# A change to a kernel

A Trainium2 kernel in raw Bass. Each change is traced through the code before it is run; then its result is given, and at the end why.

## The inputs

From the reference program:

~~~python
kernel_name = 'mk_decoder_postln_d1_seqx_r2_754a04'
~~~

The reference program's inputs, by name, type and shape:

~~~text
x: float32 [4, 2048, 512]
ctx_1024: float32 [4, 154, 512]
fside_1x16xSxS2_0: float32 [1, 16, 2048, 154]
L0_attn_Wq: float32 [512, 512]
L0_attn_Wk: float32 [512, 512]
L0_attn_fc1_w: float32 [16, 1]
L0_attn_fc1_b: float32 [16]
L0_attn_fc2_w: float32 [512, 16]
L0_attn_fc2_b: float32 [512]
L0_xattn_w_out: float32 [512, 512]
L0_ffn_W_in: float32 [512, 2048]
L0_ffn_b_in: float32 [2048]
L0_ffn_W_out: float32 [2048, 512]
L0_ffn_b_out: float32 [512]
~~~

## The kernel

This version passes the check below. Parts that the changes do not touch are left out, as marked.

~~~python
import numpy as np
import concourse.bass as bass
from concourse import mybir
from collections import namedtuple
from contextlib import ExitStack
F32 = mybir.dt.float32
F16 = mybir.dt.float16
BF16 = mybir.dt.bfloat16
ALU = mybir.AluOpType
ACT = mybir.ActivationFunctionType
AX = mybir.AxisListType
RMAX = bass.bass_isa.ReduceOp.max
P = 128
BATCH, SEQ, DIM = 4, 2048, 512
KEYS = 154
HEADS = 16
HD = DIM // HEADS
INNER = 16
FF = 2048
KC = DIM // P
BLK = 512
# ... lines 22 to 25 left out
GROUPS = HEADS // 4
VW = HD + 1
STACK = 3 * HD + 1
SelfAttentionDone = namedtuple("SelfAttentionDone", "x1_out ks_out kb_out proj_done raw_ready rope_ready exp_done "
                               "hT_ready y_ready scores_ready a_ready blocks jobs pieces last")
def self_attention_stage(nc, x_rows, x_cols, wq_cols, wk_cols, fc1_w, fc1_b, fc2_stack, fc2_select,
                         rope_cos, rope_sin, causal_bias, identity, key_stack, key_blocks, ks_dram, kb_dram, x1_rows, bias_rows, b_rows, rows_in,
                         block, sems):
    BLOCKS = SEQ // BLK
# ... lines 35 to 39 left out
    JOBS = 2 * KC
    BF16_MAX = (2.0 - 2.0 ** -7) * 2.0 ** 127
    with ExitStack() as ctx:
        def sb(name, shape, dt):
            return ctx.enter_context(nc.sbuf_tensor(name, shape, dt))
        def sem(name):
            return sems.enter_context(nc.semaphore(name))
        w_hi = sb("w_hi", [P, 2, KC, DIM], F16)
        w_lo = sb("w_lo", [P, 2, KC, DIM], F16)
        cos_sb = sb("cos_sb", [P, 2, SEQ], BF16)
        sin_sb = sb("sin_sb", [P, 2, SEQ], BF16)
        xc = sb("xc", [P, 2, KC, BLK], F32)
        x_hi = sb("x_hi", [P, 2, KC, BLK], F16)
        x_lo = sb("x_lo", [P, 2, KC, BLK], F16)
        raw = sb("raw", [P, 2, KC, BLK], BF16)
        rope_t = sb("rope_t", [P, 4, 2, BLK], BF16)
        mask_sb = sb("mask_sb", [P, P], BF16)
        ident_bf = sb("ident_bf", [P, P], BF16)
        ident_f = sb("ident_f", [P, P], F32)
# ... lines 59 to 65 left out
        minus_half = sb("minus_half", [P, 4], F32)
        kT = sb("kT", [P, KC, SEQ], BF16)
        qT = sb("qT", [P, 2, KC, BLK], BF16)
# ... lines 69 to 73 left out
        hT = sb("hT", [FC2_ROWS, BLK], BF16)
# ... lines 75 to 82 left out
        kb_stage = sb("kb_stage", [P, 4 * KEYS], F32)
        ks16 = sb("ks16", [STACK, 4 * KPAD], F16)
        kb16 = sb("kb16", [P, 4 * KEYS], F16)
        spacer = sb("spacer1", [P, 1], F32)
        x1 = sb("x1", [P, 2, 4, DIM], F32)
        w_stage = x1
        ps_proj = [ctx.enter_context(nc.psum_tensor(f"ps_proj{i}", [P, BLK], F32)) for i in range(2)]
# ... lines 90 to 112 left out
        rope_ready = sem("rope_ready")
# ... lines 114 to 119 left out
        a_ready = sem("a_ready")
        xs_ready = sem("xs_ready")
        y_ready = sem("y_ready")
# ... lines 123 to 144 left out
        def over_steps(eng, step):
# ... lines 146 to 157 left out
        def _(sp):
            sp.dma_start(w_stage[:, 0], wk_cols.rearrange("(c p) o -> p c o", p=P)).then_inc(weights_in[0], 16)
            sp.dma_start(xc[:, 0], x_cols[0, :, 0:BLK].rearrange("(c p) t -> p c t", p=P)).then_inc(xc_in[0], 16)
            sp.dma_start(w_stage[:, 1], wq_cols.rearrange("(c p) o -> p c o", p=P)).then_inc(weights_in[1], 16)
            sp.dma_start(xc[:, 1], x_cols[0, :, BLK:2 * BLK].rearrange("(c p) t -> p c t", p=P)).then_inc(xc_in[1], 16)
            def step(b, j):
                if inside(*at(b, j, 2)) and not (isinstance(b, int) and b < 0):
                    nb, nj = at(b, j, 2)
                    sp.wait_ge(x_lo_ready, b * BLOCKS + j + 1)
                    sp.dma_start(xc[:, nj % 2], x_cols[bass.ds(nb, 1), :, nj * BLK:(nj + 1) * BLK].rearrange(
# ... lines 168 to 177 left out
        def _(pool):
            pool.memset(minus_half[:], -0.5).then_inc(consts_set, 1)
            pool.dma_start(ident_f[:], identity).then_inc(consts_in, 16)
# ... lines 181 to 188 left out
            def root_and_store(b, j):
# ... lines 190 to 193 left out
                pool.tensor_tensor(stats[:, 3, :], var[:], minus_half[:], ALU.pow).then_inc(rstd_ready, 1)
                pool.wait_ge(x1_ready, 4 * (n + 1))
                pool.dma_start(x1_rows[bass.ds(b, 1), j * BLK:(j + 1) * BLK, :].rearrange("b (t p) d -> p (b t) d", p=P),
                               x1[:, j % 2]).then_inc(x1_out[j % 2], 16)
            def load_keys(b, j):
# ... lines 199 to 202 left out
                pool.dma_start(kb_stage[:], key_blocks[bass.ds(b, 1), :, j * 4 * KEYS:(j + 1) * 4 * KEYS].rearrange(
                    "b r k -> r (b k)")).then_inc(keys_in, 16)
            def split_keys(b, j):
# ... lines 206 to 212 left out
                pool.tensor_tensor(spacer[:], minus_half[:, 0:1], minus_half[:, 0:1], ALU.mult)
# ... lines 214 to 216 left out
                pool.tensor_tensor(ks16[HD:2 * HD, :], ks_stage[HD:2 * HD, :], ks16[HD:2 * HD, :],
# ... lines 218 to 221 left out
                pool.dma_start(kb_dram[bass.ds(b, 1), :, j * 4 * KEYS:(j + 1) * 4 * KEYS].rearrange(
                    "b r k -> r (b k)"), kb16[:]).then_inc(kb_out, 16)
                load_keys(*at(b, j, 1))
            def load_rows(b, j):
                if isinstance(b, int) and b == BATCH - 1:
                    pool.dma_start(b_rows[:, j], bias_rows[:, j * P:(j + 1) * P, :].rearrange("h p k -> p h k")).then_inc(
# ... lines 228 to 240 left out
        def _(act):
            def evacuate(b, j, job):
# ... lines 243 to 246 left out
                if job % KC == 0 and counts(n * 2 + job // KC):
                    act.wait_ge(rope_ready, n * 2 + job // KC - 1)
                act.activation(raw[:, job // KC, job % KC, :], ps_proj[job % 2][:], ACT.Copy,
# ... lines 250 to 262 left out
            def attn_relu(b, j):
# ... lines 264 to 269 left out
                act.activation(hT[:, :], ps_h16[0:FC2_ROWS, 0:BLK], ACT.Copy).then_inc(hT_ready, 1)
# ... lines 271 to 281 left out
            def scale_rows(b, j):
# ... lines 283 to 288 left out
                act.activation(xs[:], xr[:, j % 2], ACT.Copy, scale=YSCALE).then_inc(xs_ready, 1)
            def step(b, j):
                for o in range(KC):
# ... lines 292 to 301 left out
                for o in range(KC):
                    evacuate(*at(b, j, 1), KC + o)
# ... lines 304 to 319 left out
        def _(dve):
# ... lines 321 to 340 left out
            def rope_parts(b, j, m):
# ... lines 342 to 344 left out
                cos_b, sin_b = (t[:, :, j * BLK:(j + 1) * BLK] for t in (cos_sb, sin_sb))
                x_1, x_2 = raw[:, m, 0:2, :], raw[:, m, 2:4, :]
                dve.wait_ge(raw_ready, n * JOBS + KC * (m + 1))
# ... lines 348 to 353 left out
            def rope_sums(b, j, m):
# ... lines 355 to 357 left out
                if m == 0:
                    dst = kT[:, :, j * BLK:(j + 1) * BLK]
# ... lines 360 to 453 left out
            dve.tensor_copy(ident_bf[:], ident_f[:]).then_inc(operands_ready, 1)
# ... lines 455 to 492 left out
        def _(pe):
            def project(b, j, m, o):
# ... lines 495 to 497 left out
                job = m * KC + o
# ... lines 499 to 504 left out
                terms = [(w, x_, c) for w, x_ in ((w_hi, x_hi), (w_lo, x_hi), (w_hi, x_lo)) for c in range(KC)]
# ... lines 506 to 509 left out
            def scores(b, j, lo, hi):
# ... lines 511 to 514 left out
                for s, (i, k0, w) in [(s, piece) for s, piece in enumerate(PIECES) if piece[0] // 4 == j][lo:hi]:
                    if counts(b * NPIECE + s - 1):
                        pe.wait_ge(exp_done, b * NPIECE + s - 1)
                    for h in range(0, w, BLK):
                        wh = min(BLK, w - h)
                        out = ps_s[s % 2][:, h:h + wh]
                        for c in range(KC):
                            if c == KC - 1 and k0 + h + wh == (i + 1) * P:
                                pe.matmul(ps_s[s % 2][:, h + wh - P:h + wh], ident_bf[:], mask_sb[:],
                                          start=False, stop=False)
                            mm = pe.matmul(out, qT[:, j % 2, c, (i % 4) * P:(i % 4 + 1) * P],
                                           kT[:, c, k0 + h:k0 + h + wh], start=(c == 0), stop=(c == KC - 1))
# ... lines 527 to 547 left out
            def step(b, j):
                for o in range(KC):
                    project(*at(b, j, 1), 0, o)
                    if o == 0:
                        transpose_pre(*at(b, j, -1))
                    else:
                        second_layer(*at(b, j, -1), o - 1)
                if isinstance(b, int) and b * BLOCKS + j == 0:
                    pe.wait_ge(consts_in, 6 * 16)
                    pe.wait_ge(operands_ready, 1)
                scores(b, j, 0, 1)
                second_layer(*at(b, j, -1), 3)
                scores(b, j, 1, NPIECE)
                for o in range(KC):
                    project(*at(b, j, 1), 1, o)
            over_steps(pe, step)
            step(*END)
            last["transpose_pre"] = lambda: transpose_pre(*END)
            last["second_layer"] = lambda t: second_layer(*END, t)
    return SelfAttentionDone(x1_out=x1_out, ks_out=ks_out, kb_out=kb_out, proj_done=proj_done, raw_ready=raw_ready,
# ... lines 568 to 574 stand in the diff
                          w_out, identity, x2_rows, rows_in, block, done, sems, shared):
    UNITS = BATCH * SEQ // BLK
    BLOCKS = SEQ // BLK
    SCALE = float(HD) ** -0.5
    WSCALE = 64.0
    with ExitStack() as ctx:
        def sb(name, shape, dt):
            return ctx.enter_context(nc.sbuf_tensor(name, shape, dt))
        def sem(name):
# ... lines 584 to 620 stand in the diff
        ps_w = ctx.enter_context(nc.psum_tensor("ps_w", [P, 512], F32))
        ps_t = ctx.enter_context(nc.psum_tensor("ps_t", [P, 512], F32))
        ps_t16 = ps_t[:, :].bitcast(F16)
        x2_out = pair("x2_out")
        consts_in = sem("consts_in2")
        wo_in = sem("wo_in")
        half_set = sem("half_set")
        ident_ready = sem("ident_ready")
        x1_in = pair("x1_in")
        xres_in = pair("xres_in")
        kb_in = pair("kbt_in")
        ks_in = pair("kst_in")
        v_in = pair("v_in")
        bt_in = [sem(f"bt_in{g}") for g in range(GROUPS)]
        q16_ready = sem("q16_ready")
        high_ready = sem("q_high_ready")
        low_ready = sem("q_low_ready")
# ... lines 638 to 644 stand in the diff
        pv_done = sem("pv_done")
        rsum_ready = sem("rsum_ready")
        comb_ready = sem("comb_ready")
        comb_high = sem("comb_high")
        comb_split = sem("comb_split")
        wo_ready = sem("wo_ready")
        ct_done = sem("ct_done")
        ct_ready = sem("ct_ready")
        w_done = sem("w_done")
        y_ready = sem("y_ready2")
        bn_ready = sem("bn_ready")
        mv_ready = sem("mv_ready")
        vare_ready = sem("vare_ready")
        rstd_ready = sem("rstd_ready2")
        x2_ready = sem("x2_ready")
        amax_part = sem("amax_part")
        QUARTERS = 4 * UNITS
        TAIL = QUARTERS - 4
        def at(n, i, off):
            return n + (i + off) // 4, (i + off) % 4
        def inside(n, i):
            return not isinstance(n, int) or 0 <= 4 * n + i < QUARTERS
        LEAD = -8
        def over_quarters(lo, hi, quarter):
            for q in range(lo, hi):
                quarter(q // 4, q % 4, (q // 4) % 2)
        def over_spans(lo, hi, quarter):
            for q in range(lo, hi):
                quarter(q // 16, q // 4 % 4, q % 4)
# ... lines 674 to 679 stand in the diff
            return isinstance(n, int) and n == UNITS - 1
        rest = {}
        @block.sync
        def _(sp):
            def turn_heads(s, b, t):
                if not inside(4 * s + b, t):
                    return
                tile = 4 * (4 * s + b) + t
                sp.wait_ge(q16_ready, tile + 1)
                if tile >= 2:
                    sp.wait_ge(mx_done, 8 * (tile - 1))
                sp.dma_start_transpose(q_heads[:, t % 2].rearrange("p (c r) -> p c r", r=P),
                                       q16[:, t % 2]).then_inc(qT_in[t % 2], 16)
            def turn_stack(s, b, t):
                n = 4 * s + b
                if not inside(n, t):
                    return
                tile = 4 * n + t
                sp.wait_ge(mx_ready, 8 * (tile + 1))
                sp.wait_ge(high_ready, tile + 1)
                sp.wait_ge(low_ready, tile + 1)
# ... lines 701 to 707 stand in the diff
                tile = 4 * (4 * s + b) + t
                sp.wait_ge(done.x1_out[s % 2], 16 * (2 * b + s // 2 + 1))
                if not (isinstance(s, int) and tile < 2):
                    sp.wait_ge(high_ready, tile - 1)
                    sp.wait_ge(low_ready, tile - 1)
                sp.dma_start(x1t[:, t % 2], x1_rows[b].rearrange("(s t p) d -> s t p d", t=4, p=P)[
                    bass.ds(s, 1), t].rearrange("s p d -> p (s d)")).then_inc(x1_in[t % 2], 16)
            def load_residual(s, b, t):
                if not inside(4 * s + b, t):
                    return
                tile = 4 * (4 * s + b) + t
                if not (isinstance(s, int) and tile < 2):
                    sp.wait_ge(y_ready, tile - 1)
                sp.dma_start(xres[:, t % 2], x1_rows[b].rearrange("(n p) d -> n p d", p=P)[
                    bass.ds(4 * s + t, 1)].rearrange("n p d -> p (n d)")).then_inc(xres_in[t % 2], 16)
            def load_bias(s, g):
                sp.dma_start(bt_main[:, g], bias_main[4 * g:4 * g + 4].rearrange("h k (s t) -> k h s t", t=BLK)[
                    :, :, bass.ds(s, 1), :].rearrange("k h s t -> k h (s t)")).then_inc(bt_in[g], 16)
                sp.dma_start(bt_tail[:, g], bias_tail[g].rearrange("k (s t) -> k s t", t=BLK)[
# ... lines 727 to 729 left out
            def load_ks(b, e):
                rows = ks_dram[b].rearrange("r (h k) -> r h k", h=HEADS)
                sp.dma_start(ks[0:3 * HD, e], rows[0:3 * HD]).then_inc(ks_in[e], 16)
                sp.dma_start(ks[3 * HD:STACK, e], rows[3 * HD:STACK]).then_inc(ks_in[e], 16)
# ... lines 734 to 738 left out
            sp.dma_start(ident_f[:], identity).then_inc(consts_in, 16)
# ... lines 740 to 745 left out
            def quarter(s, b, i):
# ... lines 747 to 785 left out
                if not first(n) and b == 0 and i == 0:
                    sp.wait_ge(biased, 20 * n)
                    load_bias(s, GROUPS - 1)
            for q in range(-8, TAIL):
                quarter(q // 16, q // 4 % 4, q % 4)
            rest["sp"] = lambda q: quarter(q // 16, q // 4 % 4, q % 4)
        @block.gpsimd
        def _(pool):
            pool.wait_ge(done.rope_ready, 2 * done.blocks)
            pool.memset(minus_half[:], -0.5).then_inc(half_set, 1)
            def load_rows(s, t):
                pool.dma_start(b_rows[:, t], bias_rows.rearrange("h (s t p) k -> t p h s k", t=4, p=P)[
                    t, :, :, bass.ds(s, 1), :].rearrange("p h s k -> p h (s k)")).then_inc(rows_in[t], 16)
            def low_half(s, b, t):
                if not inside(4 * s + b, t):
# ... lines 801 to 809 stand in the diff
                if not inside(4 * s + b, g):
                    return
                group = 4 * (4 * s + b) + g
                pool.wait_ge(comb_high, group + 1)
                if not (isinstance(group, int) and group == 0):
                    pool.wait_ge(ct_done, group)
                pool.tensor_tensor(comb_lo[:], comb[:], comb_hi[:], ALU.subtract).then_inc(comb_split, 1)
            def reciprocal_root(s, b, t):
                if not inside(4 * s + b, t):
                    return
                tile = 4 * (4 * s + b) + t
                pool.wait_ge(vare_ready, tile + 1)
                pool.tensor_tensor(rstd[:, t % 2:t % 2 + 1], vare[:, t % 2:t % 2 + 1], minus_half[:],
                                   ALU.pow).then_inc(rstd_ready, 1)
            def finish(s, b, t):
# ... lines 825 to 832 left out
                pool.tensor_tensor(spacer[:], minus_half[:], minus_half[:], ALU.mult)
                pool.tensor_scalar(x2t[:, e], y[:, e], mv[:, e, 0:1], rstd[:, e:e + 1],
# ... lines 835 to 854 left out
            done.last["root_and_store"]()
            over_spans(-4, TAIL, quarter)
            rest["pool"] = lambda q: quarter(q // 16, q // 4 % 4, q % 4)
        @block.scalar
        def _(act):
            def token_half(nu, t):
                if not inside(nu, t):
                    return
                tile = 4 * nu + t
                act.wait_ge(x1_in[t % 2], 16 * (2 * nu + t // 2 + 1))
                if not (isinstance(tile, int) and tile < 2):
                    act.wait_ge(qT_in[t % 2], 16 * (2 * nu + t // 2))
                    act.wait_ge(low_ready, tile - 1)
                act.activation(q16[:, t % 2], x1t[:, t % 2], ACT.Copy).then_inc(q16_ready, 1)
            def stack_halves(nu, t):
# ... lines 870 to 880 stand in the diff
                group = 4 * n + g
                act.wait_ge(biased, 5 * group + k + 1)
                if k == 0 and not (isinstance(group, int) and group < 2):
                    act.wait_ge(pv_done, 2 * (group - 1))
                act.activation(pT[:, g % 2, k, :], logit[:, (g + k) % 4], ACT.Exp, scale=SCALE).then_inc(exp_done, 1)
            def combined_high(nu, g):
                if not inside(nu, g):
                    return
                group = 4 * nu + g
                act.wait_ge(comb_ready, 2 * group + 2)
                if not (isinstance(group, int) and group == 0):
                    act.wait_ge(ct_done, group)
                act.activation(comb_hi[:], comb[:], ACT.Copy).then_inc(comb_high, 1)
            def copy_combined(nu, g, eu):
                if not inside(nu, g):
# ... lines 896 to 899 left out
                act.activation(combT[:, eu, :, g, :], ps_t16.rearrange("p (a t) -> p a t", a=2),
                               ACT.Copy).then_inc(ct_ready, 1)
# ... lines 902 to 908 left out
                stack_halves(*at(n, i, 6))
                weights(n, i, 4)
                token_half(*at(n, i, 7))
            over_quarters(LEAD, -5, quarter)
            done.last["exps"]()
            done.last["attn_relu"]()
            over_quarters(-5, -4, quarter)
            for t in range(4):
                done.last["squares"](t)
            over_quarters(-4, TAIL, quarter)
            rest["act"] = lambda q: quarter(q // 4, q % 4, (q // 4) % 2)
        @block.vector
        def _(dve):
            def maximum(nu, t, k):
                if not inside(nu, t):
# ... lines 924 to 932 stand in the diff
                    return
                at = 20 * n + 5 * g + k
                dve.wait_ge(lg_done, at + 1)
                if first(n) and g == 0 and k == 0:
                    for j in range(2):
                        dve.wait_ge(done.x1_out[j], 16 * done.blocks // 2)
                    dve.wait_ge(done.ks_out, 16 * done.blocks)
                    dve.wait_ge(done.kb_out, 16 * done.blocks)
                if k == 0:
                    dve.wait_ge(bt_in[g], 32 * (n // 4 + 1))
                if not (isinstance(at, int) and at < 4):
                    dve.wait_ge(exp_done, at - 3)
                bias = bt_tail[:, g] if k == 0 else bt_main[:, g, k - 1]
                dve.tensor_tensor(logit[:, (g + k) % 4], ps_l[(5 * g + k) % 2][:], bias, ALU.add).then_inc(biased, 1)
            def normalise(nu, g, c):
# ... lines 948 to 954 left out
                dve.reciprocal(rsum[:, c].rearrange("p t h -> p (t h)"), o[:, :, HD]).then_inc(rsum_ready, 1)
# ... lines 956 to 958 left out
                dve.tensor_tensor(comb[:, c].rearrange("p t (h d) -> p (t h) d", d=HD), o[:, :, 0:HD],
                                  rsum[:, c].rearrange("p t h -> p (t h)")[:, :, None].to_broadcast([P, 8, HD]),
                                  ALU.mult).then_inc(comb_ready, 1)
            def residual(nu, t):
# ... lines 963 to 973 left out
                dve.bn_stats(bn[:, s], y[:, s]).then_inc(bn_ready, 1)
                dve.wait_ge(bn_ready, tile + 1)
                dve.memset(bn_spacer[:], 0.0)
                dve.bn_aggr(mv[:, s], bn[:, s]).then_inc(mv_ready, 1)
# ... lines 978 to 980 left out
                dve.tensor_scalar(vare[:, s:s + 1], mv[:, s, 1:2], EPS, None, ALU.add).then_inc(vare_ready, 1)
            dve.wait_ge(consts_in, 16)
            dve.tensor_copy(ident_h[:], ident_f[:]).then_inc(ident_ready, 1)
            dve.memset(stack[:, :, :, STACK:P], 0.0).then_inc(ident_ready, 1)
# ... lines 985 to 991 left out
            def split_w_out():
                dve.wait_ge(wo_in, 32)
                for half, stage in enumerate((y, x2t)):
                    dve.tensor_scalar(wo_hi[:, 2 * half:2 * half + 2], stage[:], WSCALE, None,
                                      ALU.mult).then_inc(wo_ready, 1)
                for half, stage in enumerate((y, x2t)):
                    dve.wait_ge(wo_ready, half + 1)
                    dve.scalar_tensor_tensor(out=wo_lo[:, 2 * half:2 * half + 2].rearrange("p c n -> p (c n)"),
                                             in0=stage[:].rearrange("p c n -> p (c n)"), scalar=WSCALE,
                                             in1=wo_hi[:, 2 * half:2 * half + 2].rearrange("p c n -> p (c n)"),
# ... lines 1002 to 1018 left out
            def last_maximum(amax_set):
                dve.wait_ge(amax_part, QUARTERS)
                dve.tensor_reduce(shared.amax_run[:], amax_t[:], AX.X, ALU.max).then_inc(amax_set, 1)
# ... lines 1022 to 1031 left out
        def _(pe):
            def max_pair(nu, t, eu, k):
# ... lines 1034 to 1037 left out
                    pe.wait_ge(qT_in[t % 2], 16 * (2 * nu + t // 2 + 1))
                    pe.wait_ge(kb_in[eu], 16 * (nu // 2 + 1))
                    pe.wait_ge(rows_in[t], 16 * (nu // 4 + 1))
                if not (isinstance(tile, int) and 8 * tile + k < 2):
                    pe.wait_ge(mx_ready, 8 * tile + k - 1)
                out = ps_m[k % 2][:, 0:2 * KEYS]
                pe.matmul(out, q_heads[:, t % 2, (k // 2) * P:(k // 2 + 1) * P],
                          kb[:, eu, 2 * k * KEYS:(2 * k + 2) * KEYS], start=True, stop=False)
                pe.matmul(out, ident_h[:], b_rows[:, t, 2 * k:2 * k + 2, :],
                          start=False, stop=True).then_inc(mx_done, 1)
            def logits(n, e, g, k):
                if not inside(n, g):
                    return
                at = 20 * n + 5 * g + k
                if first(n) and g == 0 and k == 0:
                    pe.wait_ge(done.exp_done, done.pieces)
# ... lines 1054 to 1061 stand in the diff
                out = ps_l[(5 * g + k) % 2]
                if k == 0:
                    for j in range(4):
                        mm = pe.matmul(out[KTAIL * j:KTAIL * (j + 1), :], ks[:, e, 4 * g + j, P:KPAD],
                                       qs[0:STACK, e, 4 * g + j, :], start=True, stop=True)
                else:
                    mm = pe.matmul(out[:, :], ks[:, e, 4 * g + k - 1, 0:P], qs[0:STACK, e, 4 * g + k - 1, :],
                                   start=True, stop=True)
                mm.then_inc(lg_done, 1)
            def values(nu, g, eu, t, part):
                if not inside(nu, g):
                    return
                c = t // 2
                at = 2 * (4 * nu + g) + c
                if part == 0 and t % 2 == 0:
                    pe.wait_ge(exp_done, 5 * (4 * nu + g + 1))
# ... lines 1078 to 1092 left out
            def transpose_combined(nu, g):
# ... lines 1094 to 1098 left out
                for a, half in enumerate((comb_hi, comb_lo)):
                    for t in range(4):
                        mm = pe.transpose(ps_t16[:, (4 * a + t) * P:(4 * a + t + 1) * P], half[:, t // 2, t % 2, :],
                                          ident_h[:])
                mm.then_inc(ct_done, 1)
            def project(nu, t, eu, c):
# ... lines 1105 to 1113 left out
                for a, w in ((0, wo_hi), (1, wo_hi), (0, wo_lo)):
                    mm = pe.matmul(ps_w[:], combT[:, eu, a, c, t * P:(t + 1) * P], w[:, c, :],
                                   start=(c == 0 and a == 0 and w is wo_hi), stop=(c == KC - 1 and w is wo_lo))
                if c == KC - 1:
# ... lines 1118 to 1140 left out
    return CrossAttentionTail(quarters=range(TAIL, QUARTERS + 9), first=TAIL, biased=biased, lg_done=lg_done,
                              mx_ready=mx_ready, amax_part=amax_part, x2_out=x2_out, **rest)
def feed_forward_stage(nc, x2_rows, w_in_rows, b_in, w_out_rows, b_out, hidden, resid, out, block, sems, shared, tail):
    NBLK = BATCH * SEQ // BLK
    FC = FF // P
# ... lines 1146 to 1150 left out
    with ExitStack() as outer:
        def keep(name, shape, dt):
            return outer.enter_context(nc.sbuf_tensor(name, shape, dt, side="right"))
        w2 = keep("w2", [P, FC, DIM], F16)
# ... lines 1155 to 1158 left out
        hT = keep("hT4", [P, FG, 4, BLK], F32)
        hT_in = [sems.enter_context(nc.semaphore(f"hT_in{g}")) for g in range(FG)]
        with ExitStack() as ctx:
            def sb(name, shape, dt):
                return ctx.enter_context(nc.sbuf_tensor(name, shape, dt))
            def sem(name):
                return sems.enter_context(nc.semaphore(name))
            def pair(name):
                return [sem(f"{name}{i}") for i in range(2)]
            ident_h, amax_run_x = shared.ident_h, shared.amax_run
            b_in_sb, amax1, w_scale, col_scale = shared.b_in_sb, shared.amax1, shared.w_scale, shared.col_scale
            ax_all, x_scale = shared.ax_all, shared.x_scale
            w_stage = shared.bt_main
            w1 = shared.b_rows[:].rearrange("p t h k -> p (t h k)")[:, 0:KC * FF].rearrange("p (c f) -> p c f", c=KC)
            xb = sb("xb", [P, 2, 4, DIM], F32)
            x_hi = sb("x_hi3", [P, 2, 4, DIM], F16)
            x_lo = sb("x_lo3", [P, 2, 4, DIM], F16)
            w_pair = sb("w_int", [P, 2, 4, DIM], F16)
            x_int = sb("x_int", [P, 4, DIM], F32)
            xT = sb("xT", [P, 2, 2, 4, KC, P], F16)
            h = sb("h", [P, FG, 4, BLK], F32)
# ... lines 1180 to 1184 left out
            amax_run = sb("amax_run3", [P, 1], F32)
            w_int = [w_pair[:, 0], w_pair[:, 1], x_hi[:, 1], x_lo[:, 1]]
            ps_t = [ctx.enter_context(nc.psum_tensor(f"ps_t3{i}", [P, 512], F32)) for i in range(2)]
            ps_h = [ctx.enter_context(nc.psum_tensor(f"ps_h3{i}", [P, BLK], F32)) for i in range(4)]
# ... lines 1189 to 1204 left out
            xb_in = pair("xb_in")
# ... lines 1206 to 1208 left out
            xT_in = pair("xT_in")
# ... lines 1210 to 1213 left out
            h_out = [sem(f"h_out{g}") for g in range(FG)]
            @block.sync
            def _(sp):
                def turn(n, e):
                    if not (isinstance(n, int) and n < 2):
                        sp.wait_ge(h_done, 16 * (n - 1))
                    for a, (half, ready) in enumerate(((x_hi, x_hi_ready), (x_lo, x_lo_ready))):
                        sp.wait_ge(ready, n + 1)
                        sp.dma_start_transpose(xT[:, e, a].rearrange("p t c r -> p (t c) r"),
                                               half[:, e].rearrange("p t d -> p (t d)")).then_inc(xT_in[e], 16)
                def load_w(g):
                    src = w_in_rows if g < FG else w_out_rows
                    r = (g % FG) * 4 * P
                    sp.dma_start(w_stage[:, g % FG], src[r:r + 4 * P, :].rearrange("(c p) i -> p c i", p=P)).then_inc(
                        w_in_sem[g % FG], 16)
                for q in tail.quarters:
# ... lines 1230 to 1235 stand in the diff
                        load_w(g)
                    if g == FG - 1:
                        sp.wait_ge(tail.lg_done, 20 * NBLK)
                        for n in range(2):
                            for e in range(2):
                                sp.wait_ge(tail.x2_out[e], 32 * (4 * n + 1))
                            sp.dma_start(xb[:, n], x2_blocks[n]).then_inc(xb_in[n], 16)
                turn(0, 0)
                for e in range(2):
                    sp.wait_ge(tail.x2_out[e], 32 * NBLK)
                sp.dma_start(b_out_sb[:], b_out.rearrange("(a d) -> a d", a=1).to_broadcast([P, DIM])).then_inc(b_out_in, 16)
                turn(1, 1)
                for n in range(2, NBLK):
                    if n > 2:
                        turn(n - 1, (n - 1) % 2)
# ... lines 1251 to 1261 left out
            def _(pool):
                for q in tail.quarters:
                    tail.pool(q)
                pool.wait_ge(amax_set, 1)
                pool.partition_all_reduce(ax_all[:], amax_run_x[:], P, RMAX).then_inc(reduced, 1)
                for e in range(2):
                    pool.wait_ge(tail.x2_out[e], 32 * NBLK)
# ... lines 1269 to 1296 left out
                pool.partition_all_reduce(amax_h[:], amax_run[:], P, RMAX).then_inc(reduced, 1)
# ... lines 1298 to 1301 left out
            def _(act):
                def copy_weights(g, c):
                    k = 4 * g + c
                    act.wait_ge(wT_done, k + 1)
                    act.activation(w1[:, :, k * P:(k + 1) * P],
                                   ps_t[k % 2][:, :].bitcast(F16)[:, 0:KC * P].rearrange("p (c t) -> p c t", t=P),
                                   ACT.Copy).then_inc(wT_ready, 1)
                for q in tail.quarters:
                    tail.act(q)
# ... lines 1311 to 1313 left out
                for e in range(2):
                    act.wait_ge(tail.x2_out[e], 32 * NBLK)
                def blk(n, e):
                    for f in range(FC):
# ... lines 1318 to 1325 left out
                        act.activation(h[:, f // 4, f % 4, :], ps_h[f % 4][:], ACT.Gelu,
                                       bias=b_in_sb[:, f:f + 1], scale=col_scale[:, f:f + 1]).then_inc(h_ready, 1)
# ... lines 1328 to 1335 left out
            def _(dve):
                def weight_scales(g):
                    s = g % FG
                    am = (amax1 if g < FG else amax2)[:, 4 * (g % FG):4 * (g % FG) + 4]
# ... lines 1340 to 1344 left out
                    dve.reciprocal(w_scale[:, s], am).then_inc(amax_ready, 1)
                    dve.wait_ge(amax_ready, 3 * g + 3)
                    dve.tensor_scalar(w_scale[:, s], w_scale[:, s], W_MAX, None, ALU.mult).then_inc(w_scaled, 1)
                def quantise_w_in(g):
                    weight_scales(g)
                    dve.wait_ge(w_scaled, g + 1)
                    for c in range(4):
                        dve.tensor_scalar(w_stage[:, g, c, :], w_stage[:, g, c, :], w_scale[:, g, c:c + 1], ROUND,
# ... lines 1353 to 1355 left out
                def quantise_w_out(i):
# ... lines 1357 to 1360 left out
                    for c in range(4):
                        dve.tensor_scalar(w_stage[:, s, c, :], w_stage[:, s, c, :], w_scale[:, s, c:c + 1], ROUND,
# ... lines 1363 to 1366 left out
                def split(n, e):
# ... lines 1368 to 1373 left out
                    dve.tensor_scalar(x_int[:], xb[:, e], x_scale[:], ROUND, ALU.mult, ALU.add).then_inc(x_shifted, 1)
# ... lines 1375 to 1386 left out
                def running_max(n, g):
# ... lines 1388 to 1393 left out
                    dve.tensor_tensor(amax_run[:], amax_run[:], amax_t[:], ALU.max).then_inc(h_run, 1)
                def x_scales():
                    dve.wait_ge(reduced, 1)
                    dve.tensor_scalar(ax_all[:], ax_all[:], TINY, None, ALU.max).then_inc(scale_step, 1)
                    dve.wait_ge(scale_step, 1)
                    dve.reciprocal(x_scale[:], ax_all[:]).then_inc(scale_step, 1)
                    dve.wait_ge(scale_step, 2)
                    dve.tensor_scalar(x_scale[:], x_scale[:], A_MAX, None, ALU.mult).then_inc(scale_step, 1)
                    dve.wait_ge(scale_step, 3)
                def unit_scales(g):
                    dve.wait_ge(amax_ready, 3 * g + 2)
                    dve.tensor_scalar(col_scale[:, 4 * g:4 * g + 4], amax1[:, 4 * g:4 * g + 4], ax_all[:],
                                      1.0 / (A_MAX * W_MAX), ALU.mult, ALU.mult).then_inc(scale_step, 1)
                for q in tail.quarters:
                    tail.dve(q)
                    if q - tail.first in (2, 3, 5, 7):
                        quantise_w_in({2: 0, 3: 1, 5: 2, 7: 3}[q - tail.first])
                tail.last_maximum(amax_set)
# ... lines 1412 to 1417 left out
                for e in range(2):
                    dve.wait_ge(tail.x2_out[e], 32 * NBLK)
                dve.memset(amax_run[:], 0.0).then_inc(h_run, 1)
# ... lines 1421 to 1440 left out
            def _(pe):
                def transpose_weights(k):
# ... lines 1443 to 1445 left out
                    for c in range(KC):
                        mm = pe.transpose(ps_t[k % 2][:, :].bitcast(F16)[:, c * P:(c + 1) * P],
                                          w_int[k // 4][:, k % 4, c * P:(c + 1) * P], ident_h[:])
                    mm.then_inc(wT_done, 1)
                for q in tail.quarters:
                    tail.pe(q)
                pe.wait_ge(tail.mx_ready, 32 * NBLK)
# ... lines 1453 to 1455 left out
                def blk(n, e):
# ... lines 1457 to 1460 left out
                    for f in range(FC):
                        if 16 * n + f >= 4:
                            pe.wait_ge(h_ready, 16 * n + f - 3)
                        for a in range(2):
                            for c in range(KC):
                                mm = pe.matmul(ps_h[f % 4][:], w1[:, c, f * P:(f + 1) * P], xT[:, e, a, :, c, :],
                                               start=(a == 0 and c == 0), stop=(a == 1 and c == KC - 1))
# ... lines 1468 to 1475 left out
        with ExitStack() as ctx:
            def sb(name, shape, dt):
                return ctx.enter_context(nc.sbuf_tensor(name, shape, dt))
            def sem(name):
                return sems.enter_context(nc.semaphore(name))
            def pair(name):
                return [sem(f"{name}{i}") for i in range(2)]
            h_scale = sb("h_scale", [P, 1], F32)
            o_scale = sb("o_scale", [P, 1], F32)
            minus_half = sb("minus_half4", [P, 1], F32)
            round_c = sb("round_c", [P, 1], F32)
            bn = sb("bn4", [P, 2, 6], F32)
            bn_spacer = sb("bn_spacer4", [P, 1], F32)
            mv = sb("mv4", [P, 2, 2], F32)
            vare = sb("vare4", [P, 2], F32)
            rstd = sb("rstd4", [P, 2], F32)
            g_hi = sb("g_hi", [P, 2, FC, BLK], F16)
            g_lo = sb("g_lo", [P, 2, FC, BLK], F16)
# ... lines 1494 to 1496 left out
            g32 = shared.bt_main
# ... lines 1498 to 1501 left out
            xrb_in = pair("xrb_in")
# ... lines 1503 to 1513 left out
            out_done = pair("out_done")
# ... lines 1515 to 1539 left out
            def _(pool):
                pool.memset(minus_half[:], -0.5).then_inc(half_set, 1)
                pool.wait_ge(half_set, 1)
                def root(n, t):
                    s = t % 2
                    pool.wait_ge(vare_ready, 4 * n + t + 1)
                    pool.tensor_tensor(rstd[:, s:s + 1], vare[:, s:s + 1], minus_half[:], ALU.pow).then_inc(rstd_ready, 1)
# ... lines 1547 to 1560 left out
            def _(act):
# ... lines 1562 to 1568 left out
                def high(n, e, g):
# ... lines 1570 to 1573 left out
                    act.activation(g_hi[:, e, 4 * g:4 * g + 4, :], g32[:, g], ACT.Copy).then_inc(hi_ready, 1)
# ... lines 1575 to 1592 left out
            def _(dve):
# ... lines 1594 to 1621 left out
                def residual(n, t):
# ... lines 1623 to 1631 left out
                    dve.bn_stats(bn[:, s], y[:, s]).then_inc(bn_ready, 1)
                    dve.wait_ge(bn_ready, tile + 1)
                    dve.memset(bn_spacer[:], 0.0)
                    dve.bn_aggr(mv[:, s], bn[:, s]).then_inc(mv_ready, 1)
                    dve.wait_ge(mv_ready, tile + 1)
                    dve.tensor_scalar(vare[:, s:s + 1], mv[:, s, 1:2], EPS, None, ALU.add).then_inc(vare_ready, 1)
                def finish(n, t):
# ... lines 1639 to 1643 left out
                    dve.tensor_scalar(o[:, s], y[:, s], mv[:, s, 0:1], rstd[:, s:s + 1],
# ... lines 1645 to 1685 left out
                blk(NBLK - 2, 0)
                blk(NBLK - 1, 1)
def build(nc, x_rows, x_cols, wq_cols, wk_cols, fc1_w, fc1_b, fc2_stack, fc2_select, rope_cos, rope_sin, causal_bias,
          identity, key_stack, key_blocks, v_main, v_tail, bias_rows, bias_main, bias_tail, w_out,
          w_in_rows, b_in, w_out_rows, b_out, out):
    x1_rows = nc.dram_tensor("x1_rows", (BATCH, SEQ, DIM), F32).ap()
    x2_rows = nc.dram_tensor("x2_rows", (BATCH, SEQ, DIM), F32).ap()
    ks_dram = nc.dram_tensor("ks_dram", (BATCH, STACK, HEADS * KPAD), F16).ap()
    kb_dram = nc.dram_tensor("kb_dram", (BATCH, P, HEADS * KEYS), F16).ap()
    hidden = nc.dram_tensor("hidden", (BATCH * SEQ // BLK, 4, P, 4, BLK), F32).ap()
    resid = nc.dram_tensor("resid", (BATCH * SEQ // BLK, P, 4, DIM), F32).ap()
    with nc.Block() as block, ExitStack() as sems:
        def lasting(name, shape, dt, **where):
            return sems.enter_context(nc.sbuf_tensor(name, shape, dt, **where))
        rows_in = [sems.enter_context(nc.semaphore(f"rows_in{t}")) for t in range(4)]
        b_rows = lasting("b_rows", [P, 4, HEADS, KEYS], F16, side="right")
# ... lines 1702 to 1713 stand in the diff
def rope_tables():
    inv_freq = np.float32(32.0) ** (-np.arange(0, DIM, 2, dtype=np.float32) / np.float32(DIM))
    angle = inv_freq[:, None] * np.arange(SEQ, dtype=np.float32)[None, :]
    return np.cos(angle).astype(np.dtype("bfloat16")), np.sin(angle).astype(np.dtype("bfloat16"))
def host_arrays(**inputs):
    arr = {k: np.asarray(v) for k, v in inputs.items()}
    cos, sin = rope_tables()
    q, k = np.meshgrid(np.arange(P), np.arange(P), indexing="ij")
    bias = arr["fside_1x16xSxS2_0"][0]
    ctxk = arr["ctx_1024"].reshape(BATCH, KEYS, HEADS, HD)
    by_dim = ctxk.transpose(0, 3, 2, 1)
    key_stack = np.zeros((BATCH, STACK, HEADS, KPAD), np.float32)
    for r in range(3):
        key_stack[:, r * HD:(r + 1) * HD, :, :KEYS] = by_dim
    key_stack[:, 3 * HD, :, :KEYS] = 1.0
    key_blocks = np.zeros((BATCH, 4, HD, GROUPS, 4, KEYS), np.float32)
    v_main = np.ones((BATCH, P, HEADS, VW), np.float32)
    v_main[:, :, :, :HD] = ctxk[:, :P]
    v_tail = np.zeros((BATCH, 4, KTAIL, GROUPS, 4, VW), np.float32)
    bias_tail = np.full((GROUPS, 4, KTAIL, SEQ), -1e30, np.float32)
    tail = KEYS - P
    for j in range(4):
        key_blocks[:, j, :, :, j, :] = by_dim[:, :, j::4, :]
        v_tail[:, j, :tail, :, j, :HD] = ctxk[:, P:, j::4, :]
        v_tail[:, j, :tail, :, j, HD] = 1.0
        bias_tail[:, j, :tail, :] = bias[j::4, :, P:].transpose(0, 2, 1)
    out = dict(
        key_stack=key_stack.reshape(BATCH, STACK, HEADS * KPAD),
        key_blocks=key_blocks.reshape(BATCH, P, HEADS * KEYS),
        v_main=v_main,
        v_tail=v_tail.reshape(BATCH, P, GROUPS, 4 * VW),
        bias_rows=bias,
        bias_main=bias[:, :, :P].transpose(0, 2, 1),
        bias_tail=bias_tail.reshape(GROUPS, P, SEQ),
        w_out=arr["L0_xattn_w_out"],
        w_in_rows=arr["L0_ffn_W_in"].T,
        b_in=arr["L0_ffn_b_in"].reshape(FF // P, P).T,
# ... lines 1751 to 1780 left out
~~~

## The check

Each version is built for the chip and then run in the instruction-level simulator with its race detector on. The run must end, and the outputs must be finite and agree with the reference within bounds. A version can fail by a data race, a semaphore race, a deadlock, NaN or inf, wrong values, a read of memory that it has not written, or a refusal by the build. The simulator fills memory that was never written with NaN and refuses most reads of bytes that still belong to an earlier tile.

## Change 1, to the kernel above

~~~diff
--- before.py
+++ after.py
@@ -568,7 +568,7 @@
                              rope_ready=rope_ready, exp_done=exp_done, hT_ready=hT_ready, y_ready=y_ready,
                              scores_ready=scores_ready, a_ready=a_ready, blocks=NBLOCKS, jobs=NBLOCKS * JOBS,
                              pieces=BATCH * NPIECE, last=last)
-Lasting = namedtuple("Lasting", "ident_f ident_h amax_run b_in_sb amax1 w_scale col_scale ax_all x_scale b_rows bt_main")
+Lasting = namedtuple("Lasting", "ident_h amax_run b_in_sb amax1 w_scale col_scale ax_all x_scale b_rows bt_main")
 CrossAttentionTail = namedtuple("CrossAttentionTail", "sp pool act dve pe quarters first biased lg_done mx_ready amax_part "
                                 "x2_out last_maximum")
 def cross_attention_stage(nc, x1_rows, ks_dram, kb_dram, v_main, v_tail, bias_rows, bias_main, bias_tail,
@@ -584,37 +584,36 @@
             return sems.enter_context(nc.semaphore(name))
         def pair(name):
             return [sem(f"{name}{i}") for i in range(2)]
-        ident_f, ident_h, b_rows, bt_main = shared.ident_f, shared.ident_h, shared.b_rows, shared.bt_main
+        ident_h, b_rows, bt_main = shared.ident_h, shared.b_rows, shared.bt_main
         qs = sb("qs", [P, 2, HEADS, BLK], F16)
         kb = sb("kb", [P, 2, HEADS * KEYS], F16)
         ks = sb("ks", [STACK, 2, HEADS, KPAD], F16)
         x1t = sb("x1t", [P, 2, DIM], F32)
-        stack = sb("stack", [P, 2, HEADS, P], F16)
+        stack = sb("stack", [P, 3, HEADS, P], F16)
         q16 = sb("q16", [P, 2, DIM], F16)
         q_heads = sb("q_heads", [P, 2, DIM], F16)
         wo_hi = sb("wo_hi", [P, KC, DIM], F16)
         wo_lo = sb("wo_lo", [P, KC, DIM], F16)
-        minus_half = sb("minus_half2", [P, 1], F32)
+        ident_f = wo_hi[:, 0, 0:2 * P].bitcast(F32)
+        misc = sb("misc", [P, 39], F32)
+        minus_half, bn_spacer, spacer = misc[:, 0:1], misc[:, 1:2], misc[:, 2:3]
+        vare, rstd = misc[:, 3:5], misc[:, 5:7]
+        mv = misc[:, 7:11].rearrange("p (e k) -> p e k", e=2)
+        bn = misc[:, 11:23].rearrange("p (e k) -> p e k", e=2)
+        rsum = misc[:, 23:39].rearrange("p (c t h) -> p c t h", c=2, t=2)
         vm = sb("vm", [P, 2, HEADS, VW], F32)
         vt = sb("vt", [P, 2, GROUPS, 4 * VW], F32)
         bt_tail = sb("bt_tail", [P, GROUPS, BLK], F32)
         logit = sb("logit", [P, 4, BLK], F32)
         pT = sb("pT", [P, 2, 5, BLK], F32)
-        rsum = sb("rsum", [P, 2, 2, 4], F32)
         comb = sb("comb", [P, 2, 2, P], F32)
         comb_hi = sb("comb_hi", [P, 2, 2, P], F16)
         comb_lo = sb("comb_lo", [P, 2, 2, P], F16)
         combT = sb("combT", [P, 2, 2, KC, BLK], F16)
         xres = sb("xres", [P, 2, DIM], F32)
         y = sb("y2", [P, 2, DIM], F32)
-        bn = sb("bn", [P, 2, 6], F32)
-        bn_spacer = sb("bn_spacer", [P, 1], F32)
-        mv = sb("mv", [P, 2, 2], F32)
-        vare = sb("vare", [P, 2], F32)
-        rstd = sb("rstd", [P, 2], F32)
         x2t = sb("x2t", [P, 2, DIM], F32)
         amax_t = sb("amax_t", [P, 4 * UNITS], F32)
-        spacer = sb("spacer", [P, 1], F32)
         ps_m = [ctx.enter_context(nc.psum_tensor(f"ps_m{i}", [P, 512], F32)) for i in range(2)]
         ps_l = [ctx.enter_context(nc.psum_tensor(f"ps_l{i}", [P, 512], F32)) for i in range(2)]
         ps_o = [ctx.enter_context(nc.psum_tensor(f"ps_o{i}", [P, 512], F32)) for i in range(2)]
@@ -638,7 +637,7 @@
         qT_in = pair("qT_in")
         mx_done = sem("mx_done")
         mx_ready = sem("mx_ready")
-        st_in = pair("st_in")
+        st_in = [sem(f"st_in{i}") for i in range(3)]
         lg_done = sem("lg_done")
         biased = sem("biased")
         exp_done = sem("exp_done2")
@@ -674,6 +673,8 @@
         def span_at(s, b, i, off):
             k = 4 * b + i + off
             return s + k // 16, k // 4 % 4, k % 4
+        def stack_turned(eng, tile):
+            eng.wait_ge(st_in[tile % 3], 16 * (tile // 3 + 1))
         def first(n):
             return isinstance(n, int) and n == 0
         def last(n):
@@ -701,7 +702,7 @@
                 if n >= 2:
                     sp.wait_ge(lg_done, 20 * (n - 1))
                 sp.dma_start_transpose(qs[:, n % 2, :, t * P:(t + 1) * P],
-                                       stack[:, t % 2].rearrange("p h d -> p (h d)")).then_inc(st_in[t % 2], 16)
+                                       stack[:, tile % 3].rearrange("p h d -> p (h d)")).then_inc(st_in[tile % 3], 16)
             def load_x1(s, b, t):
                 if not inside(4 * s + b, t):
                     return
@@ -801,9 +802,9 @@
                     return
                 tile = 4 * (4 * s + b) + t
                 pool.wait_ge(q16_ready, tile + 1)
-                if not (isinstance(tile, int) and tile < 2):
-                    pool.wait_ge(st_in[t % 2], 16 * (2 * (4 * s + b) + t // 2))
-                pool.tensor_tensor(stack[:, t % 2, :, 2 * HD:3 * HD],
+                if tile >= 3:
+                    stack_turned(pool, tile - 3)
+                pool.tensor_tensor(stack[:, tile % 3, :, 2 * HD:3 * HD],
                                    x1t[:, t % 2].rearrange("p (h d) -> p h d", d=HD),
                                    q16[:, t % 2].rearrange("p (h d) -> p h d", d=HD), ALU.subtract).then_inc(low_ready, 1)
             def combined_low(s, b, g):
@@ -870,11 +871,11 @@
                 if not inside(nu, t):
                     return
                 tile = 4 * nu + t
-                if not (isinstance(tile, int) and tile < 2):
-                    act.wait_ge(st_in[t % 2], 16 * (2 * nu + t // 2))
+                if tile >= 3:
+                    stack_turned(act, tile - 3)
                 x = x1t[:, t % 2].rearrange("p (h d) -> p h d", d=HD)
-                act.activation(stack[:, t % 2, :, 0:HD], x, ACT.Copy)
-                act.activation(stack[:, t % 2, :, HD:2 * HD], x, ACT.Copy).then_inc(high_ready, 1)
+                act.activation(stack[:, tile % 3, :, 0:HD], x, ACT.Copy)
+                act.activation(stack[:, tile % 3, :, HD:2 * HD], x, ACT.Copy).then_inc(high_ready, 1)
             def weights(n, g, k):
                 if not inside(n, g):
                     return
@@ -924,9 +925,9 @@
                     return
                 tile = 4 * nu + t
                 dve.wait_ge(mx_done, 8 * tile + k + 1)
-                if k == 0 and not (isinstance(tile, int) and tile < 2):
-                    dve.wait_ge(st_in[t % 2], 16 * (2 * nu + t // 2))
-                dve.tensor_reduce(stack[:, t % 2, 2 * k:2 * k + 2, 3 * HD], ps_m[k % 2][:, 0:2 * KEYS].rearrange(
+                if k == 0 and tile >= 3:
+                    stack_turned(dve, tile - 3)
+                dve.tensor_reduce(stack[:, tile % 3, 2 * k:2 * k + 2, 3 * HD], ps_m[k % 2][:, 0:2 * KEYS].rearrange(
                     "p (h k) -> p h k", h=2), AX.X, ALU.max, negate=True).then_inc(mx_ready, 1)
             def add_bias(n, g, k):
                 if not inside(n, g):
@@ -1054,8 +1055,8 @@
                     pe.wait_ge(done.y_ready, 4 * done.blocks)
                     pe.wait_ge(done.hT_ready, done.blocks)
                 if g == 0 and k == 0:
-                    pe.wait_ge(st_in[0], 32 * (n + 1))
-                    pe.wait_ge(st_in[1], 32 * (n + 1))
+                    for tile in range(4 * n + 1, 4 * n + 4):
+                        stack_turned(pe, tile)
                     pe.wait_ge(ks_in[e], 32 * (n // 2 + 1))
                 if not (isinstance(at, int) and at < 2):
                     pe.wait_ge(biased, at - 1)
@@ -1230,6 +1231,7 @@
                     tail.sp(q)
                     g = q - tail.first - 1
                     if g == 0:
+                        sp.wait_ge(tail.mx_ready, 8 * 4 * NBLK)
                         sp.dma_start(b_in_sb[:], b_in).then_inc(consts_in, 16)
                     if 0 <= g < FG:
                         sp.wait_ge(tail.biased, 20 * (NBLK - 1) + 5 * (g + 1))
@@ -1702,12 +1704,14 @@
         done = self_attention_stage(nc, x_rows, x_cols, wq_cols, wk_cols, fc1_w, fc1_b, fc2_stack, fc2_select, rope_cos,
                                     rope_sin, causal_bias, identity, key_stack, key_blocks, ks_dram, kb_dram, x1_rows,
                                     bias_rows, b_rows, rows_in, block, sems)
-        shared = Lasting(ident_f=lasting("ident_f2", [P, P], F32), ident_h=lasting("ident_h", [P, P], F16),
-                         amax_run=lasting("amax_run", [P, 1], F32), b_in_sb=lasting("b_in_sb", [P, FF // P], F32),
-                         amax1=lasting("amax1", [P, FF // P], F32), w_scale=lasting("w_scale", [P, 4, 4], F32),
-                         col_scale=lasting("col_scale", [P, FF // P], F32), ax_all=lasting("ax_all", [P, 1], F32),
-                         x_scale=lasting("x_scale", [P, 1], F32), b_rows=b_rows,
-                         bt_main=lasting("bt_main", [P, GROUPS, 4, BLK], F32, side="right"))
+        ident_h = lasting("ident_h", [P, P], F16)
+        bt_main = lasting("bt_main", [P, GROUPS, 4, BLK], F32, side="right")
+        spare = b_rows[:].rearrange("p t h k -> p (t h k)")[:, KC * FF:].bitcast(F32)
+        F = FF // P
+        shared = Lasting(ident_h=ident_h, b_rows=b_rows, bt_main=bt_main, b_in_sb=spare[:, 0:F], amax1=spare[:, F:2 * F],
+                         w_scale=spare[:, 2 * F:3 * F].rearrange("p (g c) -> p g c", c=4), col_scale=spare[:, 3 * F:4 * F],
+                         amax_run=spare[:, 4 * F:4 * F + 1], ax_all=spare[:, 4 * F + 1:4 * F + 2],
+                         x_scale=spare[:, 4 * F + 2:4 * F + 3])
         tail = cross_attention_stage(nc, x1_rows, ks_dram, kb_dram, v_main, v_tail, bias_rows, bias_main, bias_tail, w_out,
                                      identity, x2_rows, rows_in, block, done, sems, shared)
         feed_forward_stage(nc, x2_rows, w_in_rows, b_in, w_out_rows, b_out, hidden, resid, out, block, sems, shared, tail)
~~~

### Trace

1. The hunks in order.
   - `Lasting` loses `ident_f`.
   - In the cross stage, `stack` goes from 2 to 3 slots. `ident_f` becomes a view of `wo_hi`. `minus_half`, `bn_spacer`, `spacer`, `vare`, `rstd`, `mv`, `bn` and `rsum` become views of `misc`.
   - `st_in` becomes three semaphores, and `stack_turned` is added.
   - SP, Pool, ACT and DVE index `stack` by `tile % 3`. PE waits for tiles 4n+1 to 4n+3.
   - SP gains `sp.wait_ge(tail.mx_ready, 8 * 4 * NBLK)` before the `b_in_sb` load.
   - The small lasting buffers move into the end of `b_rows`.

2. Slots and counts. Tile 0 uses slot 0, target 16; tile 3 uses slot 0, target 32; tile 31 uses slot 1, target 176; tile 63 uses slot 0, target 352. Before tile 3 is written, `stack_turned(..., 0)` waits for `st_in[0] >= 16`. Pool, ACT and DVE each carry this wait, and DVE's k = 0 wait covers k = 1 to 7. Every loop is a Python range, so `tile >= 3` compares integers.

3. Can two transposes in flight fill one semaphore? The DMA of tile 3 waits for `mx_ready >= 32`. DVE writes tile 3 only after `st_in[0] >= 16`, so tile 0 has landed in full. Counts on one semaphore never mix.

4. PE waits for three tiles, but unit n reads four. For n = 0 it waits for `st_in[1] >= 16`, `st_in[2] >= 16`, `st_in[0] >= 32`. The last includes tile 0. Tiles 4n and 4n+3 always share a slot, so this holds for n = 15 too (60 and 63, target 352).

5. Did the shorter reuse distance protect something else? `x1t` reuse waits for `high_ready` and `low_ready` at tile - 1, `q16` for `qT_in` and `low_ready`, `q_heads` for `mx_done`, `qs` for `lg_done`. None borrows the old `st_in` wait. The padding memset is `stack[:, :, :, STACK:P]`, so it covers the third slot, and the 97 other columns are written by ACT, Pool and DVE.

6. Space, bytes per partition, with KPAD 160 inferred from `P:KPAD` feeding 32-row outputs. Left: ident_h 256, qs 32768, kb 9856, ks 10240, x1t 4096, stack 12288, q16 2048, q_heads 2048, wo_hi 4096, wo_lo 4096, misc 156, vm 4224, vt 4224, bt_tail 8192, logit 8192, pT 20480, comb 2048, comb_hi and comb_lo 2048, combT 16384, xres 4096, y 4096, x2t 4096, amax_t 256. The sum is 160284. Right: b_rows 19712, bt_main 32768. The total is 212764 against the about 208 KiB that the Trainium skill's SBUF page leaves. Rounding `misc` up to 160 still fits.

7. Do the moved addresses land on live first-stage memory? The first stage runs w_hi 0, w_lo 8192, cos 16384, sin 24576, xc 32768, x_hi 49152, x_lo 57344, raw 65536, rope_t 73728 to 81920, mask_sb to 82176. `misc` starts at 81792, so `minus_half` is inside rope_t; its memset waits for `done.rope_ready` at the full count, which suits it. `rsum` spans 81884 to 81948 and reaches into mask_sb, which PE reads. DVE writes `rsum` only after PE's cross-stage work, which follows the last scores on PE; DVE has also waited for `lg_done`. Closed.

8. `stack` is now 57216 to 69504. Its first 128 bytes touch x_hi, but the same projection matmuls read x_hi and x_lo, so the event freeing x_lo frees both. The rest is x_lo and raw. `q16`, at 69504, was in raw before as well (about 66188).

9. `ident_f` moves from byte 0 (w_hi) to 73600 to 74112, raw and rope_t. SP's load therefore needs the rope work finished. The waits around it, lines 734 to 738 and 740 to 745, are left out. ACT's `q16` write into raw shows only a wait on `x1_in`, which suggests a rope wait earlier on SP, but its place is not printed. The moves of `vm`, `vt`, `y` and `x2t` also meet first-stage buffers whose offsets or waits are left out. No printed line shows a conflict.

10. Is `ident_f` read before `wo_hi` overwrites it? DVE waits for `consts_in`, copies to `ident_h`, and later runs `split_w_out` itself. The reader precedes the writer on VectorE, and between them DVE waits for `mx_done`, from PE matmuls that read `ident_h` and are issued after PE's wait for `ident_ready`. Printed later stages use only `ident_h`.

11. `spare`. b_rows has 9856 F16 elements; w1 takes 8192; the remaining 1664 are 832 F32, and 67 are used. Byte 16384 is aligned. The bytes belong to `b_rows[:, 3]`, read by PE up to tile 63. The `b_in_sb` load now waits for `mx_ready >= 512`, after those reads. The first DVE write to `amax1` or `w_scale` shown is at tail quarter 2, after DVE itself waited for `mx_done >= 512` in program order. `col_scale`, `amax_run` and `ax_all` come later. w1 stays below byte 16384.

12. Can the new SP wait lock? It sits at quarter 61, and all maxima must precede the unit-15 logits begun at quarter 60. SP next waits for `biased >= 305`, which already needs those logits and so those maxima. It adds no new dependency.

13. Feed-forward overlays. xb, x_hi and x_lo occupy exactly qs (256 to 33024), and `lg_done` at 320 guards the xb loads. xT is 49408 to 65792, over ks, x1t and stack, whose last transposes preceded the last logits. h starts at 65792 and is written after ACT's full `x2_out` waits, so misc and the weights are finished.

14. Operands. The Pool and DVE views are plain SBUF slices, F32 throughout and four-byte aligned. The separate spacer columns keep the intervening instructions. The 2-D `rstd[:, e:e + 1]` and 3-D `mv[:, e, 0:1]` keep their shapes.

15. The slot counts, fit and `spare` reuse close. The riskiest new access is the `ident_f` load into raw and rope_t. The copy after `consts_in` closes its read side; its write side rests on left-out waits, leaving a race as the residual risk. The forecast is a pass.

Verdict before the run: it passes the check (chance of passing: 77 in 100).

### Result

The version passed the check. It also gave the right result on a Trainium2 chip.

## Why change 1 passed

A near version failed with a data race:

~~~text
RaceCondition: Single-core race (core 0)
WRITE(y) without proper synchronization with prior op WRITE(misc) which is Pool instruction #170, but this WRITE is only synchronized with Pool instructions through #168.
Prior Instruction I-6549 :  PL Memset wait:S[rope_ready]>=32 out=[dt.float32@misc_set:[[39, 128], [1, 1]]] mode=Const constant=3204448256  update:S[half_set]++1
[cut]
~~~

From that version to this one:

~~~diff
--- before.py
+++ after.py
@@ -596,4 +596,10 @@
         wo_lo = sb("wo_lo", [P, KC, DIM], F16)
         ident_f = wo_hi[:, 0, 0:2 * P].bitcast(F32)
+        misc = sb("misc", [P, 39], F32)
+        minus_half, bn_spacer, spacer = misc[:, 0:1], misc[:, 1:2], misc[:, 2:3]
+        vare, rstd = misc[:, 3:5], misc[:, 5:7]
+        mv = misc[:, 7:11].rearrange("p (e k) -> p e k", e=2)
+        bn = misc[:, 11:23].rearrange("p (e k) -> p e k", e=2)
+        rsum = misc[:, 23:39].rearrange("p (c t h) -> p c t h", c=2, t=2)
         vm = sb("vm", [P, 2, HEADS, VW], F32)
         vt = sb("vt", [P, 2, GROUPS, 4 * VW], F32)
@@ -609,10 +615,4 @@
         x2t = sb("x2t", [P, 2, DIM], F32)
         amax_t = sb("amax_t", [P, 4 * UNITS], F32)
-        misc = sb("misc", [P, 39], F32)
-        minus_half, bn_spacer, spacer = misc[:, 0:1], misc[:, 1:2], misc[:, 2:3]
-        vare, rstd = misc[:, 3:5], misc[:, 5:7]
-        mv = misc[:, 7:11].rearrange("p (e k) -> p e k", e=2)
-        bn = misc[:, 11:23].rearrange("p (e k) -> p e k", e=2)
-        rsum = misc[:, 23:39].rearrange("p (c t h) -> p c t h", c=2, t=2)
         ps_m = [ctx.enter_context(nc.psum_tensor(f"ps_m{i}", [P, 512], F32)) for i in range(2)]
         ps_l = [ctx.enter_context(nc.psum_tensor(f"ps_l{i}", [P, 512], F32)) for i in range(2)]
~~~

The change turns `minus_half` into the first column of `misc`. Pool fills it early: `pool.memset(minus_half[:], -0.5)` is issued right after `pool.wait_ge(done.rope_ready, 2 * done.blocks)`, which is 32. So bytes that are dead once the last rope is done may lie beneath `minus_half`.

Declaration order decides this. Directly after `wo_lo`, `misc` begins at byte 81792, counting KPAD as 160. The first stage's `rope_t` covers 73728 to 81920, so `minus_half` lies inside it, and `rope_ready` is the event that frees it. The last 28 bytes of `misc` lie on `mask_sb`. They belong to `rsum`, which DVE writes only after cross-stage PE work that follows the last scores.

The near version declared `misc` after `amax_t`, about byte 160128. Its message shows the same memset with `wait:S[rope_ready]>=32`, and a `WRITE(y)` ordered with Pool only through #168 while the memset is #170. That `y` is likely the first stage's buffer, since the cross stage names its own "y2"; its declaration is left out. Attention output is still being produced when the last rope ends, so `rope_ready` does not release it.

The rule comes from the message and the code: overlapping allocations need an ordering between old and new users, and this wait gives it only for buffers whose last use comes no later than the last rope, such as `rope_t`.

The trace in hindsight. The forecast was right. Step 7 decided it: it placed `minus_half` inside `rope_t`, named the `rope_ready` wait, and separated the part of `rsum` on `mask_sb`. The near run confirms that this placement matters.

The slot targets 16, 32, 176 and 352, the total of 212764 bytes, the 67 of 832 spare elements and the waits 512 and 305 recount.

Step 6 inferred KPAD. Step 9 left open the write of `ident_f` into raw and rope_t, and the moves of `vm`, `vt`, `y` and `x2t`. Step 11 relied on the left-out order of DVE's quarters. The pass shows no race there in the checker, and the chip run gave the right result, though the ordering lines remain unprinted.

To carry over. When small buffers are merged or moved in a stack of overlapping stages, compute the byte range of the one written earliest. Check that the wait before that first write covers the last use of whichever earlier-stage buffer lies there.
